# A change to a kernel

A Trainium2 kernel in raw Bass. Each change is traced through the code before it is run; then its result is given, and at the end why.

## The inputs

From the reference program:

~~~python
kernel_name = 'mk_hybrid_d2_jaxref_r8_81f2cd'
~~~

The reference program's inputs, by name, type and shape:

~~~text
L0_attn_a_x: float32 [32, 256, 128]
L0_attn_a_W_dq: float32 [32, 128]
L0_attn_a_W_uq: float32 [128, 32]
L0_attn_a_W_dkv: float32 [32, 128]
L0_attn_a_W_uk: float32 [128, 32]
L0_attn_a_W_uv: float32 [128, 32]
L0_attn_a_W_o: float32 [128, 128]
L0_attn_b_Wq: float32 [128, 128]
L0_attn_b_Wk: float32 [128, 128]
L0_attn_b_Wv: float32 [128, 128]
L0_attn_b_Wo: float32 [128, 128]
L0_ffn_gate_w: float32 [8, 128]
L0_ffn_w1: float32 [8, 128, 128]
L0_ffn_b1: float32 [8, 128]
L0_ffn_w2: float32 [8, 128, 128]
L0_ffn_b2: float32 [8, 128]
L0_ffn_w3: float32 [8, 128, 128]
L0_ffn_b3: float32 [8, 128]
L0_ffn_sw1: float32 [256, 128]
L0_ffn_sw2: float32 [256, 128]
L0_ffn_sw3: float32 [128, 256]
L1_attn_a_Wq: float32 [128, 1024]
L1_attn_a_Wk: float32 [128, 1024]
L1_attn_a_Wv: float32 [128, 1024]
L1_attn_a_Wo: float32 [1024, 128]
L1_attn_a_proj: float32 [64, 64]
L1_attn_b_Wq: float32 [128, 128]
L1_attn_b_Wk: float32 [128, 128]
L1_attn_b_Wv: float32 [128, 128]
L1_attn_b_Wb: float32 [128, 4]
L1_attn_b_conv_q_w: float32 [128, 4]
L1_attn_b_conv_k_w: float32 [128, 4]
L1_attn_b_conv_v_w: float32 [128, 4]
L1_attn_b_local_w: float32 [128, 7]
L1_attn_b_mid_w: float32 [128, 25]
L1_attn_b_r_w1: float32 [184, 368]
L1_attn_b_r_b1: float32 [368]
L1_attn_b_r_w2: float32 [368, 16]
L1_attn_b_r_b2: float32 [16]
L1_attn_b_mix_w: float32 [4, 32]
L1_attn_b_onorm_w: float32 [32]
L1_attn_b_Wo: float32 [128, 128]
L1_ffn_gate_w: float32 [128, 8]
L1_ffn_w1: float32 [8, 128, 512]
L1_ffn_w2: float32 [8, 512, 128]
~~~

## The kernel

This version passes the check below. Parts that the changes do not touch are left out, as marked.

~~~python
from contextlib import ExitStack
import numpy as np
import concourse.bass as bass
from concourse import mybir
F32 = mybir.dt.float32
BF16 = mybir.dt.bfloat16
ALU = mybir.AluOpType
ACT = mybir.ActivationFunctionType
AX = mybir.AxisListType
# ... lines 10 to 16 stand in the diff
    def __init__(self, sem, per, credit):
        self.sem, self.per, self.credit = sem, per, per if credit else 0
    def now(self, i, n=None):
        return i * self.per + (self.per if n is None else n) + self.credit
    def last(self, i, n=None):
        assert self.credit
        return i * self.per + (self.per if n is None else n)
class Stage:
    def __init__(self, nc, name):
        self.nc, self.name, self.ctx = nc, name, ExitStack()
        self.counters = []
    def __enter__(self):
        self.ctx.__enter__()
        return self
    def sb(self, name, shape, dt=F32):
        return self.ctx.enter_context(self.nc.sbuf_tensor(f"{self.name}_{name}", shape, dt))
    def ps(self, name, cols, dt=F32):
        return self.ctx.enter_context(self.nc.psum_tensor(f"{self.name}_{name}", [P, cols], dt))
    def semaphore(self, name, per, credit=False):
        s = Counter(self.ctx.enter_context(self.nc.semaphore(f"{self.name}_{name}")), per, credit)
        self.counters.append(s)
        return s
    def chain(self):
        return self.semaphore("vector_chain", 1)
    def give_credits(self, eng):
        for s in self.counters:
            if s.credit:
                eng.sem_inc(s.sem, s.credit)
# ... lines 45 to 51 left out
class Chain:
    def __init__(self, eng, counter):
        self.eng, self.sem, self.n = eng, counter.sem, 0
    def restart(self):
        self.eng.sem_clear(self.sem)
        self.n = 0
    def mark(self, ins):
        self.n += 1
        ins.then_inc(self.sem, 1)
        return self.n
    def need(self, n):
        self.eng.wait_ge(self.sem, n)
    def link(self, ins):
        self.need(self.mark(ins))
def const_table():
    p = np.arange(P)[:, None]
    f = np.arange(P)[None, :]
    parts = {
        "ident": (p == f),
        "neg_after": np.where(f > p, NEG, 0.0),
        "upto_f": (p <= f),
        "head_rows": ((p // 8) % 4 == np.arange(4)[None, :]),
# ... lines 74 to 78 left out
        "same_head8": (p // 8 == f // 8),
# ... lines 80 to 93 left out
    def c(self, name):
        a, b = CONST_AT[name]
        return self.consts[:, a:b]
def residual(sh, vec, c, i, y, done):
    x = sh.x[:, bass.ds(2 * i, 2), :]
    n = c.mark(vec.tensor_tensor(x, x, y, ALU.add))
    c.need(n)
    for k in range(2):
        ins = vec.bn_stats(sh.stats[:, bass.ds(2 * i + k, 1), :], sh.x[:, bass.ds(2 * i + k, 1), :])
    if done is not None:
        ins.then_inc(done.sem, 1)
def front_vector(sh, st, vec, ch, i, xhat):
    for k in range(2):
        ins = vec.tensor_scalar(xhat[:, k, :], sh.x[:, bass.ds(2 * i + k, 1), :],
                                sh.mean[:, bass.ds(2 * i + k, 1)], sh.rstd[:, bass.ds(2 * i + k, 1)],
                                ALU.subtract, ALU.mult)
    return ins
def finish_stats(sh, name):
    nc = sh.nc
    with Stage(nc, name) as st:
# ... lines 114 to 116 left out
        with nc.Block() as block:
            s, mean, rstd = sh.stats, sh.mean[:, 0:sh.tiles], sh.rstd[:, 0:sh.tiles]
            @block.vector
            def _(vec):
# ... lines 121 to 126 left out
                vec.scalar_tensor_tensor(var[:], var[:], 1.0 / D, dm[:], ALU.mult, ALU.add).then_inc(var_ready.sem, 1)
# ... lines 128 to 131 left out
            def _(act):
                act.wait_ge(var_ready.sem, 1)
                act.activation(var[:], var[:], ACT.Sqrt).then_inc(std_ready.sem, 1)
def latent_attention(sh, w):
    nc, NH, HS, L = sh.nc, 16, 8, 32
    SCALE = float(HS) ** -0.5
    NS = sh.seqs
    with Stage(nc, "latent") as st:
# ... lines 140 to 142 left out
        xhat, xT = st.sb("xhat", [P, 2, P]), st.sb("xT", [P, T])
        q_h, k_f = st.sb("q_h", [P, 4, T]), st.sb("k_f", [P, T])
        v_pad = st.sb("v_pad", [P, 2, NH * (P + HS)])
# ... lines 146 to 149 left out
        S = st.ps("scores", 2048)
        PT = st.ps("probsT_ps", 1024)
        FR = st.ps("front_ps", 512)
        O = st.ps("out_ps", 512)
        ch = st.chain()
        prep = st.semaphore("prep", 1)
        prep_sb = st.semaphore("prep_sb", 1)
        zeroed = st.semaphore("zeroed", 1)
        xhat_ready = st.semaphore("xhat_ready", 1)
        xT_ps, xT_sb = st.semaphore("xT_ps", 1), st.semaphore("xT_sb", 1)
        qk_ps, v_ps = st.semaphore("qk_ps", 1), st.semaphore("v_ps", 1)
        q_ready, k_ready, v_ready = (st.semaphore(n, 1) for n in ("q_ready", "k_ready", "v_ready"))
        scored = st.semaphore("scored", 6)
# ... lines 163 to 165 left out
        turned = st.semaphore("turned", 6, True)
        turned_sb = st.semaphore("turned_sb", 6, True)
        summed = st.semaphore("summed", 6, True)
        yT_sb, y_turned = st.semaphore("yT_sb", 1), st.semaphore("y_turned", 1)
        out_read = st.semaphore("out_read", 1, True)
        def unit(u):
            g, jp = u // 2, u % 2
# ... lines 173 to 176 left out
        def by_head(u, ap):
            g, jp = u // 2, u % 2
            rows = (0, 4) if g == 0 else (2 * g - 2, 2 * g)
            return ap.rearrange("p (j r) -> p j r", r=4)[:, 2 * jp:2 * jp + 2, rows[0]:rows[1]]
        with nc.Block() as block:
            @block.gpsimd
            def _(pool):
                st.give_credits(pool)
                pool.memset(v_pad[:], 0.0).then_inc(zeroed.sem, 1)
            @block.tensor
            def _(pe):
                def mm(out, lhsT, rhs):
                    return pe.matmul(out, lhsT, rhs, start=True, stop=True)
# ... lines 190 to 198 left out
                def turn_x():
                    for k in range(2):
                        ins = pe.transpose(FR[:, 128 * k:128 * k + 128], xhat[:, k, :], sh.c("ident"))
                    ins.then_inc(xT_ps.sem, 1)
                def project_qk():
                    mm(FR[:, 0:T], wq[:], xT[:])
                    mm(FR[:, T:2 * T], wk[:], xT[:]).then_inc(qk_ps.sem, 1)
                def project_v():
                    for k in range(2):
                        ins = mm(FR[:, 128 * k:128 * k + 128], xT[:, 128 * k:128 * k + 128], wv[:])
                    ins.then_inc(v_ps.sem, 1)
# ... lines 210 to 213 left out
                with pe.Fori(0, NS) as i:
                    def scores(u):
                        tq, heads = unit(u)
# ... lines 217 to 220 left out
                        for j, r, cols in heads:
                            c0, n = cols[0][1], 128 * len(cols)
# ... lines 223 to 235 left out
                    def values(u):
                        pe.wait_ge(turned_sb.sem, turned_sb.now(i, u + 1))
                        tq, heads = unit(u)
# ... lines 239 to 272 left out
            def _(act):
# ... lines 274 to 284 left out
                def take_x():
                    act.copy(xT[:], FR[:, 0:T]).then_inc(xT_sb.sem, 1)
# ... lines 287 to 329 left out
                        ins = vec.tensor_scalar(q_h[:, r, :], FR[:, 0:T], sh.c("head_rows")[:, r:r + 1], None, ALU.mult)
# ... lines 331 to 374 left out
def gate(sh, name, gate_w, logits, xT_all):
    nc, turns, K = sh.nc, sh.seqs // 4, 4
    with Stage(nc, name) as st:
        xhat, xT = st.sb("xhat", [P, 2, K, P]), st.sb("xT", [P, 2, K * P])
        XT = [st.ps(f"xT_ps{j}", 512) for j in range(2)]
        LG = [st.ps(f"logits_ps{j}", 512) for j in range(2)]
        xhat_ready = st.semaphore("xhat_ready", 2)
        turned, xT_sb = st.semaphore("turned", 2, True), st.semaphore("xT_sb", 2, True)
        scored, scored_sb = st.semaphore("scored", 2, True), st.semaphore("scored_sb", 2, True)
# ... lines 384 to 386 left out
            def _(pool):
                st.give_credits(pool)
                with pool.Fori(0, turns) as i:
                    for j in range(2):
                        pool.wait_ge(xT_sb.sem, xT_sb.now(i, j + 1))
                        if xT_all is not None:
                            pool.tensor_copy(xT_all[:, bass.ds(i * 1024 + 512 * j, 512)], xT[:, j, :]).then_inc(kept.sem, 1)
                        else:
                            pool.sem_inc(kept.sem, 1)
            @block.vector
            def _(vec):
                with vec.Fori(0, turns) as i:
                    for j in range(2):
                        vec.wait_ge(turned.sem, turned.last(i, j + 1))
                        for k in range(K):
                            t = 2 * K * i + K * j + k
                            ins = vec.tensor_scalar(xhat[:, j, k, :], sh.x[:, bass.ds(t, 1), :], sh.mean[:, bass.ds(t, 1)],
                                                    sh.rstd[:, bass.ds(t, 1)], ALU.subtract, ALU.mult)
                        ins.then_inc(xhat_ready.sem, 1)
# ... lines 406 to 431 left out
def softmax8(sh, name, logits, after=None):
    nc, n = sh.nc, sh.tiles
    with Stage(nc, name) as st:
        ch, shifted, expd = st.chain(), st.semaphore("shifted", 1), st.semaphore("expd", 1)
# ... lines 436 to 451 left out
            def _(act):
                act.wait_ge(shifted.sem, 1)
                act.activation(logits[:], logits[:], ACT.Exp).then_inc(expd.sem, 1)
def top2_ffn(sh, w, name):
    nc, NE, NS = sh.nc, 8, sh.seqs
    with ExitStack() as ctx:
# ... lines 458 to 483 left out
        with Stage(nc, name) as st:
# ... lines 485 to 489 left out
            GB, MB, Y = (st.ps(n, 512) for n in ("g_ps", "picked_ps", "y_ps"))
# ... lines 491 to 493 left out
            ready = st.semaphore("ready", 1)
# ... lines 495 to 503 left out
            out_ps, out_read = st.semaphore("out_ps", 1, True), st.semaphore("out_read", 1, True)
            with nc.Block() as block:
                @block.gpsimd
                def _(pool):
                    pool.memset(touch[:], 0.0)
                    pool.tensor_copy(identb[:], sh.c("ident")).then_inc(ready.sem, 1)
                    st.give_credits(pool)
                    with pool.Fori(0, NS // 2) as i:
                        pool.wait_ge(spread.sem, spread.last(i))
                        pool.tensor_copy(g[:], g_all[:, bass.ds(4 * i, 4), :])
                        pool.tensor_copy(picked[:], picked_all[:, bass.ds(4 * i, 4), :]).then_inc(staged.sem, 1)
                @block.tensor
                def _(pe):
                    pe.wait_ge(ready.sem, 1)
                    with pe.Fori(0, NS // 2) as i:
                        xT = xT_all[:, bass.ds(i * N2, N2)]
                        def prev(sig, m, n):
                            if m > 0:
                                pe.wait_ge(sig.sem, sig.now(i, m))
                            else:
                                pe.wait_ge(sig.sem, sig.last(i, m + n))
# ... lines 525 to 567 left out
                        pe.wait_ge(out_read.sem, out_read.last(i))
                        pe.wait_ge(x_taken.sem, x_taken.now(i, SH))
                        for k in range(4):
                            t = slice(128 * k, 128 * k + 128)
                            for s in range(2):
                                pe.matmul(Y[:, t], hz[:, s, t], w["B_sw3T"][:, 128 * s:128 * s + 128], start=(k == 0 and s == 0), stop=False,
                                          skip_group_check=True)
                        pe.wait_ge(total.sem, total.now(i))
                        for k in range(4):
                            t = slice(128 * k, 128 * k + 128)
                            ins = pe.matmul(Y[:, t], ysum[:, t], sh.c("ident"), start=False, stop=True, skip_group_check=True)
                        ins.then_inc(out_ps.sem, 1)
                @block.scalar
                def _(act):
                    act.wait_ge(ready.sem, 1)
                    with act.Fori(0, NS // 2) as i:
                        def masks(e):
                            act.wait_ge(spread.sem, spread.now(i, e + 1))
                            if e < 2:
                                act.wait_ge(x_taken.sem, x_taken.last(i))
# ... lines 588 to 591 left out
                        for n in range(STEPS):
                            e = n - SH
                            act.wait_ge(h_ps.sem, h_ps.now(i, n + 1))
                            if n < 2:
                                act.wait_ge(down.sem, down.last(i, NE - 1 + n))
# ... lines 597 to 605 left out
                def _(vec):
                    c = Chain(vec, ch)
                    with vec.Fori(0, NS // 2) as i:
                        c.restart()
                        vec.wait_ge(out_read.sem, out_read.last(i))
                        xT = xT_all[:, bass.ds(i * N2, N2)]
                        def scale(e):
                            vec.wait_ge(spread.sem, spread.now(i, e + 1))
                            vec.tensor_tensor(xs[:, (e + SH) % 4, :], xT, GB[:], ALU.mult).then_inc(scaled.sem, 1)
                        def third(e):
# ... lines 616 to 618 left out
                            vec.scalar_tensor_tensor(t1[:, e % 2, :], X[n % 2][:], w["B_b3T"][:, e:e + 1], picked_f[:, e % 2, :],
                                                     ALU.add, ALU.mult).then_inc(x_taken.sem, 1)
                        def second(e):
# ... lines 622 to 625 left out
                            vec.scalar_tensor_tensor(dst, H[n % 2][:], w["B_b2T"][:, e:e + 1], t1[:, e % 2, :],
                                                     ALU.add, ALU.mult).then_inc(d_taken.sem, 1)
                        scale(0)
                        vec.wait_ge(out_ps.sem, out_ps.last(i))
# ... lines 630 to 633 left out
                            scale(s + 1)
                        third(0)
                        for e in range(NE):
                            second(e)
                            if e + 3 < NE:
                                scale(e + 3)
                            if e + 1 < NE:
                                third(e + 1)
                            if e:
                                vec.wait_ge(d_taken.sem, d_taken.now(i, e + 1))
                                if e > 1:
                                    c.need(m)
                                ins = vec.tensor_tensor(ysum[:], ysum[:], y[:, e % 2, :], ALU.add)
                                if e < NE - 1:
                                    m = c.mark(ins)
                                else:
                                    ins.then_inc(total.sem, 1)
                        vec.wait_ge(out_ps.sem, out_ps.now(i))
                        for s in range(2):
                            residual(sh, vec, c, 2 * i + s, Y[:, T * s:T * s + T].rearrange("p (a b) -> p a b", a=2), out_read if s else None)
def top2_ffn_first(sh, w):
    top2_ffn(sh, w, "ffn_b")
def top2_ffn_second(sh, w):
    top2_ffn(sh, w, "ffn_d")
# ... lines 658 to 832 stand in the diff
    EPS = 1e-6
    V1 = HS + 1
    with Stage(nc, "large") as st:
        wqp, wkp = st.sb("wqp", [P, NH * HS]), st.sb("wkp", [P, NH * HS])
        xhat, xT = st.sb("xhat", [P, 2, P]), st.sb("xT", [P, T])
        e, neg, f = st.sb("e", [P, 2, 2 * T]), st.sb("neg", [P, 2, 2 * T]), st.sb("f", [P, 2, 2 * T])
        v1 = st.sb("v1", [P, 2, NH, V1])
        A, mask3 = st.sb("A", [P, 2, 2, 3 * P]), st.sb("mask3", [P, 3, P])
        den, y, yT = st.sb("den", [P, 2, 4]), st.sb("y", [P, 2, 2, 2, HS]), st.sb("yT", [P, 2, T])
        S = st.ps("scores", 2048)
        QK, O, YT, Y = (st.ps(n, 512) for n in ("qk_ps", "o_ps", "yT_ps", "y_ps"))
        ch = st.chain()
        ready = st.semaphore("ready", 1)
        prep, prep_sb = st.semaphore("prep", 1), st.semaphore("prep_sb", 1)
        xhat_ready = st.semaphore("xhat_ready", 1)
        xT_ps, xT_sb = st.semaphore("xT_ps", 1), st.semaphore("xT_sb", 1)
        v_ps, v_sb = st.semaphore("v_ps", 4), st.semaphore("v_sb", 4, True)
        qk_ps = st.semaphore("qk_ps", NU)
        neg_ready = st.semaphore("neg_ready", NU)
        elu_in, f_ready = st.semaphore("elu_in", NU), st.semaphore("f_ready", NU, True)
        scored, masked, summed = st.semaphore("scored", NU, True), st.semaphore("masked", NU, True), st.semaphore("summed", NU, True)
        y_ready, turned, turned_sb = st.semaphore("y_ready", NU, True), st.semaphore("turned", NU, True), st.semaphore("turned_sb", NU, True)
        projected = st.semaphore("projected", NU, True)
        out_read = st.semaphore("out_read", 1, True)
        with nc.Block() as block:
            def prev(eng, sig, i, m):
                if m > 0:
                    eng.wait_ge(sig.sem, sig.now(i, m))
                else:
                    eng.wait_ge(sig.sem, sig.last(i, m + sig.per))
            @block.gpsimd
            def _(pool):
                st.give_credits(pool)
                pool.memset(v1[:, :, :, HS:V1], 1.0)
                pool.memset(mask3[:, 1, :], 1.0)
                pool.tensor_copy(mask3[:, 0, :], sh.c("upto_f"))
                pool.tensor_copy(mask3[:, 2, :], sh.c("upto_f")).then_inc(ready.sem, 1)
            @block.tensor
            def _(pe):
                def mm(out, lhsT, rhs, start=True, stop=True, **k):
                    return pe.matmul(out, lhsT, rhs, start=start, stop=stop, **k)
                for n, wt in enumerate((w["E_wqT"], w["E_wkT"])):
                    for h in range(NH):
                        ins = mm(S[:, 1024 * n + HS * h:1024 * n + HS * h + HS], wt[:, P * h:P * h + P], w["E_proj"])
                ins.then_inc(prep.sem, 1)
                pe.wait_ge(prep_sb.sem, 1)
                pe.wait_ge(ready.sem, 1)
                def turn_x():
                    for k in range(2):
                        ins = pe.transpose(QK[:, 128 * k:128 * k + 128], xhat[:, k, :], sh.c("ident"))
                    ins.then_inc(xT_ps.sem, 1)
                def project(i, p):
                    prev(pe, f_ready, i, p)
                    c = slice(P * (p % NU), P * (p % NU) + P)
                    mm(QK[:, 0:T], wqp[:, c], xT[:])
                    mm(QK[:, T:2 * T], wkp[:, c], xT[:]).then_inc(qk_ps.sem, 1)
                pe.wait_ge(xhat_ready.sem, 1)
                turn_x()
                pe.wait_ge(xT_sb.sem, 1)
                project(0, 0)
                with pe.Fori(0, NS) as i:
                    def values_of(n):
                        if n >= 2:
                            pe.wait_ge(v_sb.sem, v_sb.now(i, n - 1))
                        else:
                            prev(pe, (y_ready, turned_sb)[n], i, 0)
                        mm((O, YT)[n % 2][:], xT[:, 128 * (n // 2):128 * (n // 2) + 128], w["E_wv"][:, 512 * (n % 2):512 * (n % 2) + 512]).then_inc(v_ps.sem, 1)
                    def scores(p):
                        pe.wait_ge(f_ready.sem, f_ready.now(i, p + 1))
                        prev(pe, masked, i, p - 1)
                        for a in range(2):
                            b, r = 1024 * (p % 2) + 512 * a, slice(64 * a, 64 * a + 64)
                            mm(S[:, b:b + 256], f[r, p % 2, T:T + 128], f[r, p % 2, 0:T])
                            ins = mm(S[:, b + 256:b + 384], f[r, p % 2, T + 128:2 * T], f[r, p % 2, 128:T])
                        ins.then_inc(scored.sem, 1)
                    def values(p):
                        pe.wait_ge(masked.sem, masked.now(i, p + 1))
                        if p == 0:
                            pe.wait_ge(v_sb.sem, v_sb.now(i))
                        prev(pe, y_ready, i, p)
                        for a in range(2):
                            h = 2 * p + a
                            mm(O[:, V1 * a:V1 * a + V1], A[:, p % 2, a, 0:128], v1[:, 0, h, :])
                            o = O[:, V1 * (2 + a):V1 * (2 + a) + V1]
                            mm(o, A[:, p % 2, a, 128:256], v1[:, 0, h, :], stop=False)
                            ins = mm(o, A[:, p % 2, a, 256:384], v1[:, 1, h, :], start=False)
                        ins.then_inc(summed.sem, 1)
                    def turn(p):
                        pe.wait_ge(y_ready.sem, y_ready.now(i, p + 1))
                        if p == 0:
                            pe.wait_ge(v_sb.sem, v_sb.now(i))
# ... lines 924 to 927 left out
                    def out_of(p):
                        pe.wait_ge(turned_sb.sem, turned_sb.now(i, p + 1))
                        if p == 0:
                            pe.wait_ge(out_read.sem, out_read.last(i))
# ... lines 932 to 937 left out
                    for p in range(NU + 3):
# ... lines 939 to 945 left out
                        if p == NU:
                            pe.wait_ge(f_ready.sem, f_ready.now(i))
                            pe.wait_ge(xhat_ready.sem, i + 2)
# ... lines 949 to 953 left out
                        if p == NU + 1:
                            pe.wait_ge(xT_sb.sem, i + 2)
# ... lines 956 to 959 left out
            def _(act):
                act.wait_ge(prep.sem, 1)
                act.copy(wqp[:], S[:, 0:1024])
                act.copy(wkp[:], S[:, 1024:2048]).then_inc(prep_sb.sem, 1)
                def take_x():
                    act.copy(xT[:], QK[:, 0:T]).then_inc(xT_sb.sem, 1)
                def elu_inputs(i, p):
                    act.wait_ge(qk_ps.sem, qk_ps.now(i, p + 1))
                    prev(act, f_ready, i, p - 1)
                    act.activation(neg[:, p % 2, :], QK[:], ACT.Relu, scale=-1.0).then_inc(neg_ready.sem, 1)
                    act.wait_ge(neg_ready.sem, neg_ready.now(i, p + 1))
                    act.activation(e[:, p % 2, :], neg[:, p % 2, :], ACT.Exp, scale=-1.0).then_inc(elu_in.sem, 1)
                act.wait_ge(xT_ps.sem, 1)
# ... lines 973 to 1000 left out
            def _(vec):
                c = Chain(vec, ch)
                def features(i, p):
                    vec.wait_ge(elu_in.sem, elu_in.now(i, p + 1))
                    prev(vec, scored, i, p - 1)
                    vec.scalar_tensor_tensor(f[:, p % 2, :], QK[:], 0.0, e[:, p % 2, :], ALU.max, ALU.add).then_inc(f_ready.sem, 1)
# ... lines 1007 to 1038 left out
def expert_choice_ffn(sh, w, name):
    nc, NE, NS = sh.nc, 8, sh.seqs
# ... lines 1041 to 1043 left out
    rows = min(16, NS) * NE
    groups = NS * NE // rows
    per_group = rows // NE
    with ExitStack() as ctx:
# ... lines 1048 to 1052 left out
        with Stage(nc, name + "_pick") as st:
# ... lines 1054 to 1058 left out
            ch, split = st.chain(), st.semaphore("split", 1)
            turned, turned_sb = st.semaphore("turned", 1), st.semaphore("turned_sb", 1)
# ... lines 1061 to 1064 left out
            with nc.Block() as block:
                @block.tensor
                def _(pe):
                    pe.wait_ge(split.sem, 1)
                    for g in range(groups):
                        for k in range(2):
                            c0 = g * T + 128 * k
# ... lines 1072 to 1074 left out
                    for g in range(groups):
                        for k in range(2):
                            c0 = (2 * g + k) * rows
# ... lines 1078 to 1080 left out
                def _(act):
                    act.wait_ge(turned.sem, 1)
                    act.copy(pT[:].rearrange("p g t -> p (g t)"), PT[0:rows, :]).then_inc(turned_sb.sem, 1)
                @block.vector
                def _(vec):
# ... lines 1086 to 1104 left out
                    for g in range(groups):
                        for k in range(2):
                            c0 = (2 * g + k) * rows
                            vec.tensor_copy(by_tile(slot_all, g, k), ST[:, c0:c0 + rows].rearrange("p (s e) -> p s e", e=NE))
        with Stage(nc, name) as st:
            xhat = st.sb("xhat", [P, 4, P])
# ... lines 1111 to 1117 left out
            Y = [st.ps("y0_ps", 512), st.ps("y1_ps", 512)]
            O = [st.ps("o0_ps", 512), st.ps("o1_ps", 512)]
# ... lines 1120 to 1124 left out
            turned, turned_sb = st.semaphore("turned", NE, True), st.semaphore("turned_sb", NE, True)
            scattered = st.semaphore("scattered", NE, True)
            rounded, out_read = st.semaphore("rounded", 1, True), st.semaphore("out_read", 1, True)
# ... lines 1128 to 1134 left out
                def _(pool):
                    st.give_credits(pool)
# ... lines 1137 to 1263 left out
def delta_rule_mixer(sh, w):
    nc, NH, HS, NS = sh.nc, 4, 32, sh.seqs
# ... lines 1266 to 1268 left out
    FLOOR, EPS = 0.01, 1e-5
    RC = [(0, 128), (128, 256), (256, RH)]
    LEVELS = (2, 4, 8, 16, 32, 64)
    with Stage(nc, "delta") as st:
# ... lines 1273 to 1276 left out
        prep, prep_sb, ready = (st.semaphore(n, 1) for n in ("prep", "prep_sb", "ready"))
        class Lane:
            def __init__(self, q):
                def sb(name, shape):
                    return st.sb(f"{name}{q}", shape)
# ... lines 1282 to 1284 left out
                self.xhat, self.xT = sb("xhat", [P, 2, P]), sb("xT", [P, TAPS - 1 + T])
# ... lines 1286 to 1292 left out
                self.A, self.At = sb("A", [P, 8 * P]), sb("At", [P, 8 * P])
# ... lines 1294 to 1310 left out
                self.out_read = sem("out_read", 1, True)
# ... lines 1312 to 1328 left out
        def heads(ap):
            return ap.rearrange("p k (h d) -> p (k h) d", h=NH)
# ... lines 1331 to 1363 left out
                def mm(out, lhsT, rhs, start=True, stop=True, **k):
                    return pe.matmul(out, lhsT, rhs, start=start, stop=stop, **k)
# ... lines 1366 to 1372 left out
                def turn_x(L):
                    for k in range(2):
                        ins = pe.transpose(L.B[2][:, col(k)], L.xhat[:, k, :], ident)
                    ins.then_inc(L.xT_ps.sem, 1)
# ... lines 1377 to 1518 left out
                def take_x(L):
                    act.copy(L.xT[:, TAPS - 1:TAPS - 1 + T], L.B[2][:, 0:T]).then_inc(L.xT_sb.sem, 1)
# ... lines 1521 to 1602 left out
                    ins = vec.tensor_scalar(diag[:, tau, :], sh.c("ident"), w["G_mid"][:, tau:tau + 1], None, ALU.mult)
# ... lines 1604 to 1647 left out
                            vec.tensor_tensor(mats(L.A[:, f]), four[:, :, 0:P], over("before", NH), ALU.mult)
                            vec.tensor_tensor(mats(L.Um[:, f]), four[:, :, P:2 * P], over("mT1", NH), ALU.mult)
                            vec.tensor_tensor(mats(L.At[:, f]), four[:, :, 2 * P:3 * P], over("upto_f", NH), ALU.mult).then_inc(L.gram_read.sem, 1)
                    for L in lanes:
                        vec.wait_ge(L.gram_read.sem, L.gram_read.now(i))
                        vec.tensor_tensor(mats(L.Um), mats(L.Um), over("ident", 8), ALU.add).then_inc(L.first_u.sem, 1)
# ... lines 1654 to 1792 left out
    sh = Shared()
    sh.nc, sh.seqs = nc, x_in.shape[0]
    sh.tiles = x_in.shape[0] * T // P
    with ExitStack() as ctx:
        def sb(name, shape, dt=F32):
            return ctx.enter_context(nc.sbuf_tensor(name, shape, dt))
        sh.x = sb("x", [P, sh.tiles + PAD, D])
        sh.stats = sb("stats", [P, sh.tiles, 6])
        sh.mean, sh.rstd = sb("mean", [P, sh.tiles + PAD]), sb("rstd", [P, sh.tiles + PAD])
        sh.consts = sb("consts", list(const_in.shape))
# ... lines 1803 to 1816 left out
                def _(sync):
                    for n in range(parts):
                        sync.dma_start(sh.x[:, n * step:(n + 1) * step, :], xv[:, n * step:(n + 1) * step, :]).then_inc(x_in_sb[n].sem, 16)
                @block.scalar
                def _(act):
                    act.dma_start(sh.consts[:], const_in).then_inc(weights_sb.sem, 16)
                    for k, a in weights_in.items():
                        act.dma_start(w[k][:], a).then_inc(weights_sb.sem, 16)
                    act.wait_ge(weights_sb.sem, 16 * (1 + len(w)))
                @block.vector
                def _(vec):
                    vec.memset(sh.x[:, sh.tiles:, :], 0.0)
                    vec.memset(sh.mean[:, sh.tiles:], 0.0)
                    vec.memset(sh.rstd[:, sh.tiles:], 0.0)
                    for n in range(parts):
                        vec.wait_ge(x_in_sb[n].sem, 16)
                        for t in range(n * step, (n + 1) * step):
                            vec.bn_stats(sh.stats[:, t, :], sh.x[:, t, :])
# ... lines 1835 to 1846 left out
                def _(sync):
                    sync.dma_start(out.rearrange("s (k p) d -> p (s k) d", p=P), sh.x[:, 0:sh.tiles, :]).then_inc(stored.sem, 16)
                    sync.wait_ge(stored.sem, 16)
# ... lines 1850 to 1867 left out
~~~

## The check

Each version is built for the chip and then run in the instruction-level simulator with its race detector on. The run must end, and the outputs must be finite and agree with the reference within bounds. A version can fail by a data race, a semaphore race, a deadlock, NaN or inf, wrong values, a read of memory that it has not written, or a refusal by the build. The simulator fills memory that was never written with NaN and refuses most reads of bytes that still belong to an earlier tile.

## Change 1, to the kernel above

~~~diff
--- before.py
+++ after.py
@@ -10,7 +10,7 @@
 P = 128
 D = 128
 T = 256
-PAD = 4
+PAD = 6
 LN_EPS = 1e-5
 NEG = -1e30
 class Counter:
@@ -658,175 +658,232 @@
 def linear_attention_small(sh, w):
     nc, NH, HS, NS = sh.nc, 16, 8, sh.seqs
     EPS = 1e-8
+    SLOT = 32
     with Stage(nc, "small") as st:
-        xhat, xT = st.sb("xhat", [P, 2, P]), st.sb("xT", [P, T])
-        e, f = st.sb("e", [P, 2 * T]), st.sb("f", [P, 2 * T])
-        neg = st.sb("neg", [P, 2 * T])
-        q_h, k_t = st.sb("q_h", [P, 4, T]), st.sb("k_t", [P, T])
-        v_pad, state = st.sb("v_pad", [P, 2, NH * (P + HS)]), st.sb("state", [P, P])
-        v_cols = v_pad[:].rearrange("p a (h s) -> p a h s", h=NH)[:, :, :, 0:HS]
-        A = st.sb("A", [P, 2, 1024])
+        xhat = st.sb("xhat", [P, 2, P])
+        xT = [st.sb(f"xT{s}", [P, T]) for s in range(2)]
+        f = [st.sb(f"f{s}", [P, 2 * T]) for s in range(2)]
+        q_h = [st.sb(f"q_h{s}", [P, 4, T]) for s in range(2)]
+        e, neg, k_t = st.sb("e", [P, 2 * T]), st.sb("neg", [P, 2 * T]), st.sb("k_t", [P, T])
+        v_pad, state = st.sb("v_pad", [P, 2, 4, 4 * (SLOT + HS)]), st.sb("state", [P, P])
+        v_cols = v_pad[:].rearrange("p a j (r s) -> p a (j r) s", r=4)[:, :, :, 0:HS]
+        v_flat = st.sb("v_flat", [P, P])
+        A = [st.sb(f"A{k}", [P, NH, P]) for k in range(2)]
         upto_all, qk, den, y = st.sb("upto_all", [P, T]), st.sb("qk", [P, T]), st.sb("den", [P, T]), st.sb("y", [P, T])
         S = st.ps("scores", 2048)
         FR, QK, O, Y = (st.ps(n, 512) for n in ("front_ps", "qk_ps", "o_ps", "y_ps"))
         ch = st.chain()
-        ready, mask_ready = st.semaphore("ready", 1), st.semaphore("mask_ready", 1)
+        zeroed, mask_ready = st.semaphore("zeroed", 1), st.semaphore("mask_ready", 1)
         xhat_ready = st.semaphore("xhat_ready", 1)
-        xT_ps, xT_sb = st.semaphore("xT_ps", 1), st.semaphore("xT_sb", 1)
-        qk_ps, v_ps, v_sb = st.semaphore("qk_ps", 1), st.semaphore("v_ps", 1), st.semaphore("v_sb", 1)
-        neg_ready, elu_in, f_ready, q_ready = (st.semaphore(n, 1) for n in ("neg_ready", "elu_in", "f_ready", "q_ready"))
-        kt_ps, kt_sb = st.semaphore("kt_ps", 1), st.semaphore("kt_sb", 1)
+        xT_ps, xT_sb, qk_ps = st.semaphore("xT_ps", 1), st.semaphore("xT_sb", 1), st.semaphore("qk_ps", 1)
+        neg_ready, elu_in, f_ready, qh_ready = (st.semaphore(n, 1) for n in ("neg_ready", "elu_in", "f_ready", "qh_ready"))
+        kv_ps, v_sb, kt_sb = st.semaphore("kv_ps", 1), st.semaphore("v_sb", 1), st.semaphore("kt_sb", 1)
+        scored, summed = st.semaphore("scored", 2), st.semaphore("summed", 2)
+        masked_low, copied_high, masked_high = st.semaphore("masked_low", 2), st.semaphore("copied_high", 2), st.semaphore("masked_high", 2)
         state_ps, state_sb = st.semaphore("state_ps", 1), st.semaphore("state_sb", 1)
         den_ps, den_read = st.semaphore("den_ps", 1), st.semaphore("den_read", 1)
-        scored, masked, summed = st.semaphore("scored", 4), st.semaphore("masked", 4, True), st.semaphore("summed", 4, True)
-        y_ready, out_ps, out_read = st.semaphore("y_ready", 1, True), st.semaphore("out_ps", 1), st.semaphore("out_read", 1, True)
+        y_ready, out_ps, out_read = st.semaphore("y_ready", 1), st.semaphore("out_ps", 1), st.semaphore("out_read", 1)
+        def until(eng, counter, n, m=None):
+            count = counter.now(n, m)
+            if not isinstance(count, int) or count > 0:
+                eng.wait_ge(counter.sem, count)
+        def pairs(eng, seq):
+            seq(0, 0)
+            seq(1, 1)
+            if NS > 2:
+                with eng.Fori(1, NS // 2) as i:
+                    for s in range(2):
+                        seq(2 * i + s, s)
         with nc.Block() as block:
-            @block.gpsimd
-            def _(pool):
-                st.give_credits(pool)
-                pool.tensor_copy(upto_all[:, 0:P], sh.c("upto_f"))
-                pool.memset(upto_all[:, P:T], 1.0).then_inc(mask_ready.sem, 1)
-                pool.memset(v_pad[:], 0.0).then_inc(ready.sem, 1)
             @block.tensor
             def _(pe):
                 def mm(out, lhsT, rhs, start=True, stop=True, **k):
                     return pe.matmul(out, lhsT, rhs, start=start, stop=stop, **k)
-                def turn_x():
+                def turn_x(n):
+                    until(pe, xhat_ready, n)
                     for k in range(2):
                         ins = pe.transpose(FR[:, 128 * k:128 * k + 128], xhat[:, k, :], sh.c("ident"))
                     ins.then_inc(xT_ps.sem, 1)
-                def project_qk():
-                    mm(QK[:, 0:T], w["C_wqT"], xT[:])
-                    mm(QK[:, T:2 * T], w["C_wkT"], xT[:]).then_inc(qk_ps.sem, 1)
-                def project_v():
+                def project_qk(n, s):
+                    until(pe, xT_sb, n)
+                    mm(QK[:, 0:T], w["C_wqT"], xT[s][:])
+                    mm(QK[:, T:2 * T], w["C_wkT"], xT[s][:]).then_inc(qk_ps.sem, 1)
+                def scores(n, s, k):
+                    if k == 0:
+                        until(pe, qh_ready, n)
+                        until(pe, masked_low, n - 1, 2)
+                        until(pe, copied_high, n - 1, 2)
+                    else:
+                        until(pe, masked_low, n, 1)
+                        until(pe, copied_high, n, 1)
+                    t = slice(128 * k, 128 * k + 128)
+                    for j in range(4):
+                        rows = slice(32 * j, 32 * j + 32)
+                        ins = mm(S[:, 512 * j:512 * j + 512].rearrange("p (r t) -> p r t", r=4),
+                                 f[s][rows, T + 128 * k:T + 128 * k + 128], q_h[s][rows, :, t])
+                    ins.then_inc(scored.sem, 1)
+                def turn_k_project_v(n, s):
+                    until(pe, f_ready, n + 1)
                     for k in range(2):
-                        ins = mm(FR[:, T + 128 * k:T + 128 * k + 128], xT[:, 128 * k:128 * k + 128], w["C_wvT"])
-                    ins.then_inc(v_ps.sem, 1)
-                pe.wait_ge(xhat_ready.sem, 1)
-                turn_x()
-                pe.wait_ge(xT_sb.sem, 1)
-                project_qk()
-                project_v()
-                pe.wait_ge(mask_ready.sem, 1)
-                with pe.Fori(0, NS) as i:
-                    def scores(u):
-                        k, jp = u // 2, u % 2
-                        if u < 2:
-                            pe.wait_ge(masked.sem, masked.last(i, u + 3))
-                        else:
-                            pe.wait_ge(masked.sem, masked.now(i, u - 1))
-                        t = slice(128 * k, 128 * k + 128)
-                        for j in (2 * jp, 2 * jp + 1):
-                            for r in range(4):
-                                c0 = 512 * j + 128 * r
-                                ins = mm(S[:, c0:c0 + 128], f[32 * j:32 * j + 32, T + 128 * k:T + 128 * k + 128], q_h[32 * j:32 * j + 32, r, t])
-                        ins.then_inc(scored.sem, 1)
-                    def values(u):
-                        pe.wait_ge(masked.sem, masked.now(i, u + 1))
-                        k, jp = u // 2, u % 2
-                        if u == 0:
-                            pe.wait_ge(y_ready.sem, y_ready.last(i))
-                        if u == 2:
-                            mm(O[:, 128:256], state[:], f[:, 128:256], stop=False, skip_group_check=True)
-                        for b in range(8):
-                            h = 8 * jp + b
-                            ins = mm(O[:, 128 * k:128 * k + 128], v_pad[:, k, P * h:P * h + P], A[:, u % 2, 128 * b:128 * b + 128],
-                                     start=(h == 0 and k == 0), stop=(h == NH - 1), skip_group_check=True)
-                        ins.then_inc(summed.sem, 1)
-                    pe.wait_ge(f_ready.sem, f_ready.now(i))
+                        pe.transpose(QK[:, 128 * k:128 * k + 128], f[s][:, T + 128 * k:T + 128 * k + 128], sh.c("ident"))
                     for k in range(2):
-                        ins = pe.transpose(QK[:, 128 * k:128 * k + 128], f[:, T + 128 * k:T + 128 * k + 128], sh.c("ident"))
-                    ins.then_inc(kt_ps.sem, 1)
-                    pe.wait_ge(q_ready.sem, q_ready.now(i))
-                    scores(0)
-                    scores(1)
-                    pe.wait_ge(kt_sb.sem, kt_sb.now(i))
-                    pe.wait_ge(v_sb.sem, v_sb.now(i))
-                    mm(QK[:, 0:128], k_t[:, 0:128], v_cols[:, 0])
-                    mm(QK[:, T:T + 128], k_t[:, 0:128], upto_all[:, 0:128])
-                    mm(QK[:, T + 128:2 * T], k_t[:, 0:128], upto_all[:, 128:256], stop=False)
-                    mm(QK[:, T + 128:2 * T], k_t[:, 128:256], upto_all[:, 0:128], start=False).then_inc(state_ps.sem, 1)
-                    values(0)
-                    scores(2)
-                    values(1)
-                    scores(3)
-                    pe.wait_ge(state_sb.sem, state_sb.now(i))
-                    pe.wait_ge(out_read.sem, out_read.last(i))
-                    mm(Y[:, 0:T], sh.c("same_head8"), qk[:]).then_inc(den_ps.sem, 1)
-                    pe.wait_ge(xhat_ready.sem, i + 2)
-                    turn_x()
-                    values(2)
-                    pe.wait_ge(xT_sb.sem, i + 2)
-                    project_qk()
-                    values(3)
-                    project_v()
-                    pe.wait_ge(y_ready.sem, y_ready.now(i))
+                        ins = mm(QK[:, T + 128 * k:T + 128 * k + 128], xT[s][:, 128 * k:128 * k + 128], w["C_wvT"])
+                    ins.then_inc(kv_ps.sem, 1)
+                def project_out(n):
+                    until(pe, y_ready, n)
+                    until(pe, out_read, n - 1)
                     for k in range(2):
                         ins = mm(Y[:, 128 * k:128 * k + 128], y[:, 128 * k:128 * k + 128], w["C_woT"])
                     ins.then_inc(out_ps.sem, 1)
+                def sums(n):
+                    until(pe, kt_sb, n)
+                    until(pe, v_sb, n)
+                    until(pe, state_sb, n - 1)
+                    until(pe, den_read, n - 1)
+                    mm(FR[:, T:T + 128], k_t[:, 0:128], v_flat[:])
+                    mm(Y[:, T:T + 128], k_t[:, 0:128], upto_all[:, 0:128])
+                    mm(Y[:, T + 128:2 * T], k_t[:, 0:128], upto_all[:, 128:256], stop=False)
+                    mm(Y[:, T + 128:2 * T], k_t[:, 128:256], upto_all[:, 0:128], start=False).then_inc(state_ps.sem, 1)
+                def denominators(n):
+                    until(pe, state_sb, n)
+                    mm(Y[:, T:2 * T], sh.c("same_head8"), qk[:]).then_inc(den_ps.sem, 1)
+                def values(n, s, k):
+                    until(pe, masked_low, n, k + 1)
+                    until(pe, masked_high, n, k + 1)
+                    if k == 0:
+                        until(pe, y_ready, n - 1)
+                        for j in range(4):
+                            mm(O[32 * j:32 * j + 32, 128:256], state[:, 32 * j:32 * j + 32], f[s][:, 128:256], stop=False, skip_group_check=True)
+                    for r in range(4):
+                        for j in range(4):
+                            ins = mm(O[32 * j:32 * j + 32, 128 * k:128 * k + 128], v_pad[:, k, j, 32 * r:32 * r + 32], A[k][:, 4 * j + r, :],
+                                     start=False, stop=(r == 3), skip_group_check=True)
+                    ins.then_inc(summed.sem, 1)
+                def seq(n, s):
+                    scores(n, s, 0)
+                    turn_k_project_v(n, s)
+                    turn_x(n + 2)
+                    if not isinstance(n, int) or n > 0:
+                        project_out(n - 1)
+                    scores(n, s, 1)
+                    sums(n)
+                    project_qk(n + 2, s)
+                    denominators(n)
+                    values(n, s, 0)
+                    values(n, s, 1)
+                turn_x(0)
+                project_qk(0, 0)
+                turn_x(1)
+                until(pe, f_ready, 0)
+                project_qk(1, 1)
+                pe.wait_ge(mask_ready.sem, 1)
+                pairs(pe, seq)
+                project_out(NS - 1)
             @block.scalar
             def _(act):
-                def take_x():
-                    act.copy(xT[:], FR[:, 0:T]).then_inc(xT_sb.sem, 1)
+                def take_x(n, s):
+                    until(act, xT_ps, n)
+                    act.copy(xT[s][:], FR[:, 0:T]).then_inc(xT_sb.sem, 1)
                 def elu_inputs(n):
-                    act.wait_ge(qk_ps.sem, n)
+                    until(act, qk_ps, n)
+                    until(act, f_ready, n - 1)
                     act.activation(neg[:], QK[:], ACT.Relu, scale=-1.0).then_inc(neg_ready.sem, 1)
-                    act.wait_ge(neg_ready.sem, n)
+                    until(act, neg_ready, n)
                     act.activation(e[:], neg[:], ACT.Exp, scale=-1.0).then_inc(elu_in.sem, 1)
-                act.wait_ge(xT_ps.sem, 1)
-                take_x()
+                def copy_high(n, k):
+                    until(act, scored, n, k + 1)
+                    until(act, summed, n - 1, k + 1)
+                    act.copy(A[k][:, 8:16, :], S[:, 1024:2048].rearrange("p (h t) -> p h t", h=8)).then_inc(copied_high.sem, 1)
+                def seq(n, s):
+                    copy_high(n, 0)
+                    until(act, kv_ps, n)
+                    until(act, state_ps, n - 1)
+                    act.copy(k_t[:], QK[:, 0:T]).then_inc(kt_sb.sem, 1)
+                    until(act, summed, n - 1)
+                    act.copy(v_flat[:], QK[:, T:T + 128])
+                    act.copy(v_cols, QK[:, T:2 * T].rearrange("p (a h d) -> p a h d", a=2, h=NH)).then_inc(v_sb.sem, 1)
+                    take_x(n + 2, s)
+                    copy_high(n, 1)
+                    elu_inputs(n + 2)
+                take_x(0, 0)
+                elu_inputs(0)
+                take_x(1, 1)
                 elu_inputs(1)
-                act.wait_ge(ready.sem, 1)
-                with act.Fori(0, NS) as i:
-                    act.wait_ge(v_ps.sem, v_ps.now(i))
-                    act.wait_ge(summed.sem, summed.last(i))
-                    act.copy(v_cols, FR[:, T:2 * T].rearrange("p (a h d) -> p a h d", a=2, h=NH)).then_inc(v_sb.sem, 1)
-                    act.wait_ge(kt_ps.sem, kt_ps.now(i))
-                    act.copy(k_t[:], QK[:, 0:T]).then_inc(kt_sb.sem, 1)
-                    act.wait_ge(xT_ps.sem, i + 2)
-                    take_x()
-                    act.wait_ge(f_ready.sem, f_ready.now(i))
-                    elu_inputs(i + 2)
+                act.wait_ge(zeroed.sem, 1)
+                pairs(act, seq)
+            @block.gpsimd
+            def _(pool):
+                def heads(n, s):
+                    until(pool, f_ready, n)
+                    until(pool, scored, n - 2)
+                    for r in range(4):
+                        ins = pool.tensor_scalar(q_h[s][:, r, :], f[s][:, 0:T], sh.c("head_rows")[:, r:r + 1], None, ALU.mult)
+                    ins.then_inc(qh_ready.sem, 1)
+                def mask_high(n, k):
+                    until(pool, copied_high, n, k + 1)
+                    pool.affine_select(A[k][:, 8:16, :], A[k][:, 8:16, :], [[0, 8], [1, P]], ALU.is_ge, 0.0, base=0,
+                                       channel_multiplier=-1).then_inc(masked_high.sem, 1)
+                def seq(n, s):
+                    mask_high(n, 0)
+                    mask_high(n, 1)
+                    heads(n + 2, s)
+                pool.tensor_copy(upto_all[:, 0:P], sh.c("upto_f"))
+                pool.memset(upto_all[:, P:T], 1.0).then_inc(mask_ready.sem, 1)
+                pool.memset(v_pad[:], 0.0).then_inc(zeroed.sem, 1)
+                heads(0, 0)
+                heads(1, 1)
+                pairs(pool, seq)
             @block.vector
             def _(vec):
                 c = Chain(vec, ch)
-                def features(n):
-                    vec.wait_ge(elu_in.sem, n)
-                    vec.scalar_tensor_tensor(f[:], QK[:], 0.0, e[:], ALU.max, ALU.add).then_inc(f_ready.sem, 1)
-                    vec.wait_ge(f_ready.sem, n)
-                    for r in range(4):
-                        ins = vec.tensor_scalar(q_h[:, r, :], f[:, 0:T], sh.c("head_rows")[:, r:r + 1], None, ALU.mult)
-                    ins.then_inc(q_ready.sem, 1)
-                front_vector(sh, st, vec, c, 0, xhat).then_inc(xhat_ready.sem, 1)
-                features(1)
-                with vec.Fori(0, NS) as i:
+                def normalize(n):
+                    until(vec, xT_ps, n - 1)
+                    front_vector(sh, st, vec, c, n, xhat).then_inc(xhat_ready.sem, 1)
+                def features(n, s):
+                    until(vec, elu_in, n)
+                    until(vec, summed, n - 2, 1)
+                    until(vec, scored, n - 2)
+                    until(vec, qh_ready, n - 2)
+                    vec.scalar_tensor_tensor(f[s][:], QK[:], 0.0, e[:], ALU.max, ALU.add).then_inc(f_ready.sem, 1)
+                def mask_low(n, k):
+                    until(vec, scored, n, k + 1)
+                    until(vec, summed, n - 1, k + 1)
+                    vec.tensor_tensor(A[k][:, 0:8, :], S[:, 0:1024].rearrange("p (h t) -> p h t", h=8),
+                                      sh.c("upto_f").unsqueeze(1).broadcast_to([P, 8, P]), ALU.mult).then_inc(masked_low.sem, 1)
+                def divide(n):
+                    until(vec, summed, n)
+                    until(vec, out_ps, n - 1)
+                    vec.tensor_tensor(y[:], O[:, 0:T], den[:], ALU.mult).then_inc(y_ready.sem, 1)
+                def add_back(n):
+                    until(vec, out_ps, n)
+                    residual(sh, vec, c, n, Y[:, 0:T].rearrange("p (a b) -> p a b", a=2), out_read)
+                def seq(n, s):
+                    later = not isinstance(n, int) or n > 0
+                    if later:
+                        divide(n - 1)
                     c.restart()
-                    vec.wait_ge(out_read.sem, out_read.last(i))
-                    for u in range(4):
-                        vec.wait_ge(scored.sem, scored.now(i, u + 1))
-                        if u < 2:
-                            vec.wait_ge(summed.sem, summed.last(i, u + 3))
-                        else:
-                            vec.wait_ge(summed.sem, summed.now(i, u - 1))
-                        vec.tensor_tensor(A[:, u % 2, :].rearrange("p (b t) -> p b t", b=8),
-                                          S[:, 1024 * (u % 2):1024 * (u % 2) + 1024].rearrange("p (b t) -> p b t", b=8),
-                                          sh.c("upto_f").unsqueeze(1).broadcast_to([P, 8, P]), ALU.mult).then_inc(masked.sem, 1)
-                        if u == 1:
-                            vec.wait_ge(state_ps.sem, state_ps.now(i))
-                            vec.tensor_tensor(state[:], QK[:, 0:P], sh.c("same_head8"), ALU.mult)
-                            vec.tensor_tensor(qk[:], QK[:, T:2 * T], f[:, 0:T], ALU.mult).then_inc(state_sb.sem, 1)
-                            vec.wait_ge(xT_ps.sem, xT_ps.now(i))
-                            front_vector(sh, st, vec, c, i + 1, xhat).then_inc(xhat_ready.sem, 1)
-                    vec.wait_ge(den_ps.sem, den_ps.now(i))
-                    c.link(vec.tensor_scalar(den[:], Y[:, 0:T], EPS, None, ALU.add))
-                    vec.reciprocal(den[:], den[:]).then_inc(den_read.sem, 1)
-                    vec.wait_ge(summed.sem, summed.now(i, 3))
-                    features(i + 2)
-                    vec.wait_ge(den_read.sem, den_read.now(i))
-                    vec.wait_ge(summed.sem, summed.now(i))
-                    vec.tensor_tensor(y[:], O[:, 0:T], den[:], ALU.mult).then_inc(y_ready.sem, 1)
-                    vec.wait_ge(out_ps.sem, out_ps.now(i))
-                    residual(sh, vec, c, i, Y[:, 0:T].rearrange("p (a b) -> p a b", a=2), out_read)
+                    mask_low(n, 0)
+                    if later:
+                        add_back(n - 1)
+                    mask_low(n, 1)
+                    until(vec, state_ps, n)
+                    vec.tensor_tensor(state[:], FR[:, T:T + 128], sh.c("same_head8"), ALU.mult)
+                    vec.tensor_tensor(qk[:], Y[:, T:2 * T], f[s][:, 0:T], ALU.mult).then_inc(state_sb.sem, 1)
+                    normalize(n + 3)
+                    until(vec, den_ps, n)
+                    m = c.mark(vec.tensor_scalar(den[:], Y[:, T:2 * T], EPS, None, ALU.add))
+                    c.need(m)
+                    c.link(vec.reciprocal(den[:], den[:]))
+                    vec.sem_inc(den_read.sem, 1)
+                    features(n + 2, s)
+                normalize(0)
+                normalize(1)
+                features(0, 0)
+                normalize(2)
+                features(1, 1)
+                pairs(vec, seq)
+                divide(NS - 1)
+                add_back(NS - 1)
 def linear_attention_large(sh, w):
     nc, NH, HS, NS = sh.nc, 16, 64, sh.seqs
     NU = NH // 2
~~~

### Trace

1. Hunks in order.
 - `PAD = 4` becomes 6, which lengthens `sh.x`, `sh.mean` and `sh.rstd`.
 - The tiles: `xT`, `f`, `q_h` and `A` become pairs; `v_pad` shrinks to `[P, 2, 4, 160]`; `v_flat` is new.
 - The semaphores lose every credit. `until` and `pairs` are new.
 - The tensor queue: four 512-column score matmuls per key block, `sums` into `FR[:, T:T+128]` and `Y[:, T:2T]`, and 32-row output matmuls into `O`.
 - The scalar queue copies the high heads and `v_flat`. The Pool queue makes `q_h` and masks the high heads. The vector queue masks the low heads and postpones `divide` and `add_back` by one sequence.

2. Padding and space. `normalize(n + 3)` at n = NS-1 reads tiles 2NS+4 and 2NS+5, which are the last two of PAD = 6; `vec.memset(sh.x[:, sh.tiles:, :], 0.0)` and its two siblings write them. The stage goes from about 43.5 to 46 KiB per partition, a small growth. PSUM is 4 + 4 banks, exactly eight.

3. Does the `v_pad` window pick one head? Head r of group j sits at columns 40r to 40r+7. Window 32r to 32r+31 holds it at offset 8r: r = 0 at 0, r = 1 at 8, r = 3 at 24 (120 to 127 inside 96 to 127). For r = 2 the window 64 to 95 holds only 80 to 87. Other columns are the Pool memset's zeros, and the scalar queue waits on `zeroed` before writing `v_cols`. Row 32j+8r is feature 8(4j+r), as wanted.

4. Are scores and masks aligned? Bank j of `S` holds heads 4j to 4j+3, 128 columns each, so 0:1024 is heads 0 to 7 and 1024:2048 is heads 8 to 15. Row tiles 32j write different banks. `affine_select` keeps t - p >= 0, the same set as `upto_f` (p <= f), on SBUF only. `[P,4,128]` is 512 fp32 columns, one bank.

5. Written-bits in `O`. The `state` matmul starts quadrant j and clears the whole bank there. `values(n, s, 0)` at r = 0 then finds columns 0:128 clear and overwrites; r = 1..3 add; `values(n, s, 1)` adds onto the inter-block term in 128:256. The Trainium skill's PSUM page gives clearing per bank and quadrant, so the four quadrants do not disturb one another. In `Y`, the start of 128+T is followed directly by its accumulating partner. This is sound.

6. Waits by hand. For n = 0, `until(pe, masked_low, -1, 2)` computes 0 and is skipped; `until(pe, qh_ready, 0)` waits for 1. For n = 1, `masked_low` needs 2, both low masks of n = 0. In a loop trip n is an expression and always waits. The last `features(NS+1)` needs `qh_ready` NS, `scored` 2NS, `summed` 2NS-1, all produced. No counter has a credit, so the missing `give_credits` leaves nothing short.

7. Can it lock up? In trip n, `scores(n,0)` needs `heads(n)`, which needs `features(n)` from trip n-2. `turn_k_project_v` needs `features(n+1)` from trip n-1, itself behind `values(n-1,0)`, already issued. `project_out(n-1)` needs `divide(n-1)`, first on the vector queue. `denominators` needs `state_sb`, behind `mask_low(n,1)`, whose `scores(n,1)` is earlier. `values(n,1)` needs `copy_high(n,1)`, after `take_x(n+2)`, whose `turn_x(n+2)` is earlier. No cycle. The tail closes with `project_out(NS-1)`.

8. Buffer reuse. `xT[s]`: `take_x(n+2)` follows the wait on `kv_ps` n. `f[s]`: `until(vec, summed, n - 2, 1)` with `scored` and `qh_ready` covers PE and Pool readers. `A[k]`: both copiers wait on `summed` n-1 at k+1. `v_flat` and `v_cols` follow `until(act, summed, n - 1)`. `q_h[s]` follows `scored` n-2. `k_t` follows `state_ps` n-1. The chain is cleared only after each mark was waited: marks 1, 2, 3, each with `need`. `den_read` is raised by `vec.sem_inc` after the link's wait, so it marks completion.

9. Bank sharing in `FR`. In trip n the scalar queue runs `act.copy(v_cols, ...).then_inc(v_sb.sem, 1)` and then `take_x(n + 2, s)`, reading `FR[:, 0:T]`. PE runs `sums(n)`, writing `FR[:, T:T + 128]`, the same 512-column bank and all four quadrants. Does `sums` wait for `xT_sb` n+2? Its waits are `kt_sb`, `v_sb`, `state_sb` n-1 and `den_read` n-1. `v_sb` comes before `take_x`, and `scores(n,s,1)` waits only `copied_high` at 1, earlier still. The `xT_sb` wait stands in `project_qk(n + 2, s)`, after `sums`. Nothing orders the read with the write. Columns are disjoint, but the PSUM page says a TensorE write and a ScalarE read in one bank and quadrant at once raise a collision, whatever the addresses.

10. Same question for `Y`. `add_back(n-1)` reads `Y[:, 0:T]` on the vector queue after `mask_low(n, 0)`. `sums(n)` writes `Y[:, T:2T]`. The only vector signal passed just before is `masked_low` n at 1, raised before `add_back`. `out_read` n-1 is waited in `project_out(n)`, one trip later. Unordered again. The vector read of `FR[:, T:T + 128]` after `state_ps` also has no order against `take_x`.

11. Did the replaced block have this? There `project_v` followed `xT_sb`, and `mm(Y[:, 0:T], ...)` followed `out_read.wait`; both shared banks were serialised. Those waits went with the removed code.

12. Weighing. Arithmetic, slots, counts and queue order all close. The byte ranges never overlap unordered; what remains are three unordered same-bank pairs, present from the first trip: PE write against scalar read in `FR`, from n = 1 PE write against vector read in `Y`, and vector against scalar read in `FR`. On timing alone the reads may finish during the long `scores(n,s,1)`, so the conflict is possible rather than certain on each schedule. The forecast is a data race by bank conflict, with a pass as the alternative if only overlapping bytes or actual coincidence count.

Verdict before the run: it fails with a data race (chance of passing: 46 in 100).

### Result

The version failed with a data race.

~~~text
PsumBankConflict: PSUM bank conflict (core 0): PE WRITE(small_front_ps) and the earlier Activation READ(small_front_ps) both use PSUM bank 4, partitions 0-31, and nothing orders them: the earlier instruction is Activation instruction #917 and engine PE is only synchronized with Activation instructions through #916.
Prior Instruction I-2338 : ACT TensorCopy wait:S[small_xT_ps]>=3 out=[dt.float32@small_xT0_set:[[256, 128], [1, 256]]] in=[dt.float32@small_front_ps_set:[[512, 128], [1, 256]]]  update:S[small_xT_sb]++1
Current Instruction I-1991 :  PE Matmult wait:S[small_v_sb]>=1 out=[dt.float32@small_front_ps_set+256:[[512, 128], [1, 128]]] in=[dt.float32@small_v_flat_set:[[128, 128], [1, 128]], dt.float32@small_k_t_set:[[256, 128], [1, 128]]] start_tensor_calc=True stop_tensor_calc=True tile_size=(128, 128) tile_position=(0, 0) 
~~~

## Trying a fix

Step 9 found it: I-1991 is `sums(0)`, released by `small_v_sb` at 1; I-2338 is `take_x(2, 0)`, behind `small_xT_ps` at 3, Activation #917 against #916. `sums` must wait for `xT_sb` n+2, which also orders the `state` read, and for `out_read` n-1 (step 10).

~~~diff
--- before.py
+++ after.py
@@ -741,4 +741,6 @@
                     until(pe, state_sb, n - 1)
                     until(pe, den_read, n - 1)
+                    until(pe, xT_sb, n + 2)
+                    until(pe, out_read, n - 1)
                     mm(FR[:, T:T + 128], k_t[:, 0:128], v_flat[:])
                     mm(Y[:, T:T + 128], k_t[:, 0:128], upto_all[:, 0:128])
~~~

`turn_x(n + 2)` and `project_out(n - 1)` both precede `sums(n)` on the tensor queue, so both new waits can be met without a cycle. At n = 0 the `out_read` count is 0 and is skipped. The vector read of `FR` follows `state_ps`, hence `take_x`. Each counter has one producing engine. The risk left is a second fault hidden behind the first, in the new masks, counts or 32-row output matmuls; a pass is likelier. Chance of passing: 83 in 100.

The patched version passed the check.

The run confirms that the reported conflict is gone with both waits in place, with every output within bounds; by the code it is the `xT_sb` wait that removes it, and the `out_read` wait orders the `Y` pair; the patched version was not run on a chip. The patch cures the fault. It gives up `sums(n)` overlapping `take_x(n + 2, s)` and `add_back(n - 1)`. For `FR`, `take_x` placed before the `v_cols` copy would also serve, since `v_sb` would then cover it; that order was not run. The run did not test either wait alone.

## Why change 1 failed

The deciding rule is the one on the Trainium skill's PSUM page: accesses by two engines must be ordered per bank and quadrant, not per address. Before the change, `project_v` stood behind the `xT_sb` wait, and the `Y` matmul behind the wait on `out_read`.

For two such accesses that overlap on a chip, the page reports a `PSUM_COLLISION` error and mostly wrong data in the reads. Whether these two overlap on a chip was not measured.

The trace in hindsight. Step 9 decided it and named the reported pair.

False statements:
- Step 2, "about 43.5": the old stage tiles total 43,520 bytes, which is 42.5 KiB. The new 47,104 bytes are 46 KiB.
- Step 9, "waits only `copied_high` at 1": `scores(n, s, 1)` also has `until(pe, masked_low, n, 1)`, which does not order `take_x`.
- Step 10, "The only vector signal passed just before": `sums` itself waits for `state_sb` and `den_read` at n-1; both precede `add_back(n-1)`.
- Step 12, "present from the first trip": this does not hold for all three pairs, as the same sentence's "from n = 1" for the `Y` pair, which is right, shows.

The patched version has neither further pair: `out_read` n-1 orders `Y`, and `state_ps` now follows `xT_sb`. The failing result settles step 12's doubt for this check: disjoint columns and a missing order suffice, and no actual coincidence is needed.

To carry over. When a change lets two engines access one PSUM bank and quadrant, by reads or writes and even in disjoint columns, check that waits order the two accesses, whichever comes first.
